# A change to a kernel

A Trainium2 kernel in raw Bass. Each change is traced through the code before it is run; then its result is given, and at the end why.

## The inputs

From the reference program:

~~~python
kernel_name = 'mk_adaln_attn_ffn_d1_seqx_r2_8c72aa'
~~~

The reference program's inputs, by name, type and shape:

~~~text
x: float32 [2, 2048, 512]
cond_1024: float32 [2, 512]
L0_cond_conv_b: float32 [512]
L0_cond_Wp: float32 [512, 128]
L0_cond_bp: float32 [128]
L0_cond_Ws: float32 [512, 64]
L0_cond_bs: float32 [64]
L0_cond_A_log: float32 [64]
L0_cond_dt_log: float32 [64]
L0_cond_Wo: float32 [64, 512]
L0_cond_bo: float32 [512]
L0_attn_ln_g: float32 [512]
L0_attn_ln_b: float32 [512]
L0_attn_W_in: float32 [512, 2048]
L0_attn_conv_w: float32 [1024, 1, 4]
L0_attn_conv_b: float32 [1024]
L0_attn_W_b: float32 [1024, 16]
L0_attn_W_c: float32 [1024, 16]
L0_attn_W_delta: float32 [1024, 1024]
L0_attn_b_delta: float32 [1024]
L0_attn_log_A: float32 [1024, 16]
L0_attn_Dp: float32 [1024]
L0_attn_W_out: float32 [1024, 512]
L0_cond2_base_layer: float32 [512, 512]
L0_cond2_w1: float32 [512, 512]
L0_cond2_b1: float32 [512]
L0_cond2_w2: float32 [512, 8192]
L0_cond2_b2: float32 [8192]
L0_cond2_ln_g: float32 [512]
L0_cond2_ln_b: float32 [512]
L0_ffn_w1: float32 [2048, 512]
L0_ffn_b1: float32 [2048]
L0_ffn_w2: float32 [512, 2048]
L0_ffn_b2: float32 [512]
~~~

## The kernel

This version passes the check below. Parts that the changes do not touch are left out, as marked.

~~~python
from contextlib import ExitStack
import concourse.bass as bass
from concourse import mybir
ALU = mybir.AluOpType
ACT = mybir.ActivationFunctionType
F32 = mybir.dt.float32
BF16 = mybir.dt.bfloat16
AX = mybir.AxisListType
P = 128
B, L, D = 2, 2048, 512
T = 256
NBLK = B * L // T
NT = T // P
KD = D // P
N0 = 64
DI = 1024
ND = DI // P
NS = 16
G = 4
# ... lines 20 to 25 stand in the diff
NY = N0 + 2
EPS = 1e-5
MAGIC = 12582912.0
CAP = 2.0 ** 40
# ... lines 30 to 38 left out
def jobs_of(k, bank):
    return [j for j in BANK if BANK[j] == bank and (k >= 1 or j not in BACK) and (0 <= k < NBLK or j not in TURN)
            and (k < NBLK - 1 or j in BACK + TURN)]
def jobs_before(job, k):
    bank = BANK[job]
    if isinstance(k, int):
        return sum(len(jobs_of(i, bank)) for i in range(-1, k)) + jobs_of(k, bank).index(job)
    mine = jobs_of(1, bank)
    first = len(jobs_of(-1, bank)) + len(jobs_of(0, bank))
    return len(mine) * k + (first - len(mine) + mine.index(job))
def wait(eng, sem, value):
    if isinstance(value, int) and value <= 0:
        return
    eng.wait_ge(sem, value)
def scan_phase(nc, V, big, s_big, vec, xT_in, w_p, w_s, w_o, w_in, w_bc, w_delta, w_out, f_w1, f_w2, c2_w1, c2_w2,
               lr_dram, x2_dram):
    ctx = ExitStack()
    with ctx:
        def sb(name, shape, dt=F32):
            return ctx.enter_context(nc.sbuf_tensor(name, shape, dt))
        def pb(name, shape, dt=F32):
            return ctx.enter_context(nc.psum_tensor(name, shape, dt))
# ... lines 61 to 66 stand in the diff
        Win = big[0][:, :].rearrange("p (k c) -> p k c", k=KD)
        Wbc = sb("Wbc", [P, ND, 2 * NS])
        Wd = big[1][:, :].rearrange("p (k c) -> p k c", k=ND)
        Wout = sb("Wout", [P, ND, D])
        nA = sb("nA", [P, ND, NS])
        ident = sb("ident", [P, P])
        half = sb("half", [P, NT + G])
# ... lines 74 to 84 left out
        zs = sb("zs", [P, 2, NT, DI])
        ln_full = sb("lnbuf", [P, 2 * 2 * T])
        lnbuf = ln_full[:, :].rearrange("p (s t) -> p s t", s=2)
        Mx = big[0][:, 0:4 * DI].rearrange("p (k c) -> p k c", k=4)
        Mz = big[0][:, 4 * DI:5 * DI]
        y0k = big[0][:, 6 * DI:6 * DI + 2 * T].rearrange("p (b t) -> p b t", b=2)
        y0r = sb("y0r", [P, NT, NY])
        y0s = sb("y0s", [P, 2, T + 3])
        xb = sb("xb", [P, 2, ND, T])
        delta = sb("delta", [P, 2, ND, T])
        bcs = st0[0:2 * NS, :]
        Bbc = sb("Bbc", [P, NS, T])
        Cbc = sb("Cbc", [P, NS, T])
# ... lines 98 to 103 stand in the diff
        chunk = [v.rearrange("p (k c) -> p k c", k=KD) for v in (
            delta[:, 0, :, :].rearrange("p a b -> p (a b)"), zs[:, 0, :, :].rearrange("p a b -> p (a b)"),
            xb[:, 0, :, :].rearrange("p a b -> p (a b)"))]
        wfree = Wtap[:, :, :, :].rearrange("p a b c -> p (a b c)")
# ... lines 108 to 114 left out
        MTk = ring[:, 1:RING, :, :].rearrange("p a b c -> p (a b c)")[:, 0:ND * 4 * NY]\
            .rearrange("p (m k n) -> p m k n", m=ND, k=4)
        cond = V[:, V_COND:V_COND + 2 * KD].rearrange("p (d b) -> p d b", b=2)
        NCH = 2 * RANK
        a_ps = [pb(f"a_ps{i}", [P, G, T]) for i in range(2)]
        work = [pb(f"work{i}", [P, 512]) for i in range(2)]
        yT_ps = pb("yT_ps", [P, NT, P])
        abank = [a_ps[i // 2][:, 2 * (i % 2):2 * (i % 2) + 2, :].rearrange("p a b -> p (a b)") for i in range(4)]
        u_full = pb("u_ps", [P, 512])
        u_ps = u_full[:, 0:T]
# ... lines 125 to 147 left out
        s_mxt = sem("s_mxt")
        s_mxs = sem("s_mxs")
        s_mxp = sem("s_mxp")
        s_mxc = sem("s_mxc")
# ... lines 152 to 157 stand in the diff
        s_dmin = sem("s_dmin")
        s_dln = sem("s_dln")
        s_delta = sem("s_delta")
        s_u = sem("s_u")
        s_bx = sem("s_bx")
        s_a = sem("s_a")
        s_scan = sem("s_scan")
        s_hc = sem("s_hc")
        s_tr = sem("s_tr")
# ... lines 167 to 182 left out
        def run_steps(eng, step):
            step(-1, 1, True, False, False)
            step(0, 0, True, False, True)
            with eng.Fori(0, (NBLK - 2) // 2) as i:
                step(2 * i + 1, 1, True, True, True)
                step(2 * i + 2, 0, True, True, True)
            step(NBLK - 1, 1, False, True, True)
            step(NBLK, 0, False, True, False)
        def delta_ready(eng, k, dt):
            eng.wait_ge(s_delta, 4 * k + dt // 2 + 1)
# ... lines 193 to 196 left out
        def _(sp):
# ... lines 198 to 203 left out
            sp.dma_start(big[0][:, :], w_in).then_inc(s_w[3], 16)
            sp.dma_start(Wbc[:, :, :], w_bc).then_inc(s_w[4], 16)
            sp.dma_start(big[1][:, :], w_delta).then_inc(s_w[5], 16)
            sp.dma_start(Wout[:, :, :], w_out).then_inc(s_w[6], 16)
            def step(k, par, front, back, scan):
                n = k + 1
                last = isinstance(k, int) and k == NBLK - 1
                if front and not (isinstance(k, int) and k == NBLK - 2):
# ... lines 212 to 214 left out
                if last:
                    sp.wait_ge(s_scan, NQ * k)
                    sp.dma_start(chunk[0], c2_w1).then_inc(s_cw1, 16)
                    sp.wait_ge(s_gate, ND * k)
                    sp.dma_start(chunk[1], c2_w2[0]).then_inc(s_chunk[0], 16)
                if back:
                    for tt in range(NT):
                        sp.wait_ge(free[BANK[f"WOUT{tt}"]], jobs_before(f"WOUT{tt}", k) + 1)
                        sp.dma_start(x2_dram[bass.ds(k - 1, 1), tt].rearrange("a p d -> (a p) d"),
# ... lines 224 to 231 stand in the diff
                    for c in range(1, NCH):
                        if c == 1:
                            sp.wait_ge(full[BANK["WOUT1"]], jobs_before("WOUT1", k) + 1)
                        if c == 2:
                            sp.wait_ge(s_h, 1)
                        if c >= 3:
# ... lines 238 to 243 stand in the diff
                        sp.wait_ge(s_rowst[i], 16 * NCH // 2)
# ... lines 245 to 252 stand in the diff
                        sp.dma_start(Bbc[:, G * g:G * g + G, :],
                                     bc_dram[bpar:bpar + 1, G * g:G * g + G, :].to_broadcast([P, G, T]))\
                            .then_inc(s_bl[g], 16)
                    def cload(g):
                        if scan:
                            sp.wait_ge(s_hc, NQ * n - NG + g + 1)
                        sp.dma_start(Cbc[:, G * g:G * g + G, :],
                                     bc_dram[bpar:bpar + 1, NS + G * g:NS + G * g + G, :].to_broadcast([P, G, T]))\
# ... lines 261 to 264 left out
            with sp.Fori(0, (NBLK - 4) // 2) as i:
                step(2 * i + 1, 1, True, True, True)
                step(2 * i + 2, 0, True, True, True)
            step(NBLK - 3, 1, True, True, True)
            step(NBLK - 2, 0, True, True, True)
            step(NBLK - 1, 1, False, True, True)
            step(NBLK, 0, False, True, False)
            sp.wait_ge(s_st[0], 16 * NBLK)
            sp.wait_ge(s_st[1], 16 * NBLK + 16)
        @block.gpsimd
        def _(pool):
            nc.gpsimd.memset(ident[:, :], 1.0).then_inc(s_zero, 1)
            nc.gpsimd.memset(half[:, 0:NT], -0.5).then_inc(s_zero, 1)
            nc.gpsimd.memset(half[:, NT:NT + G], 1.0).then_inc(s_zero, 1)
# ... lines 279 to 281 left out
            nc.gpsimd.memset(carry[:, :, :, :], 0.0).then_inc(s_zero, 1)
# ... lines 283 to 288 left out
            pool.wait_ge(s_zero, 10)
            nc.gpsimd.affine_select(out=ident[:, :], in_=ident[:, :], compare_op=ALU.is_equal, fill=0.0,
                                    base=0, pattern=[[-1, P]], channel_multiplier=1).then_inc(s_ident, 1)
            ident1 = half[:, NT:NT + G].rearrange("p (g o) -> p g o", o=1)
# ... lines 293 to 303 stand in the diff
                            nc.gpsimd.memset(ones, 1.0).then_inc(s_ones, 1)
                        if q == 5:
                            pool.wait_ge(s_cln, 4)
                            for b in range(2):
                                r = nc.gpsimd.tensor_tensor(cs[:, 1, b:b + 1], cs[:, 1, b:b + 1], half[:, 0:1],
                                                            ALU.pow)
                            r.then_inc(s_cpow, 1)
                    if not scan:
                        continue
                    if g == 0:
                        wait(pool, s_xb, 2 * k + (2 if dt >= ND // 2 else 1))
                        wait(pool, s_tr, NQ * k + NG * (dt - 2) + 1)
                        nc.gpsimd.tensor_tensor(xdp[:, dt % 2, :], xb[:, par, dt, :],
                                                V[:, V_DP + dt:V_DP + dt + 1].to_broadcast([P, T]), ALU.mult)\
                            .then_inc(s_xdp, 1)
                    pool.wait_ge(s_scan, NQ * k + q + 1)
                    h = ring[:, q % RING, :, :]
                    nc.gpsimd.tensor_tensor(carry[:, par, dt, G * g:G * g + G].rearrange("p (g o) -> p g o", o=1),
                                            h[:, :, T - 1:T], ident1, ALU.mult).then_inc(s_carry, 1)
# ... lines 323 to 325 left out
                    nc.gpsimd.tensor_tensor(h, h, Cbc[:, G * g:G * g + G, :], ALU.mult).then_inc(s_hc, 1)
            run_steps(pool, step)
        @block.scalar
        def _(act):
            act.wait_ge(s_vec, 16)
            nc.scalar.activation(sc0[0:N0, 0:2], V[0:N0, V_ALOG:V_ALOG + 2], ACT.Exp).then_inc(s_setA, 1)
            act.wait_ge(s_setD, 1)
            nc.scalar.activation(sc0[0:N0, 0:2], sc0[0:N0, 0:2], ACT.Ln, bias=1.0).then_inc(s_setA, 1)
            nc.scalar.activation(nA[:, :, :].rearrange("p a b -> p (a b)"), V[:, V_LOGA:V_LOGA + ND * NS], ACT.Exp)\
                .then_inc(s_setA, 1)
            def step(k, par, front, back, scan):
                n, fp = k + 1, 1 - par
# ... lines 338 to 340 left out
                def prj():
                    ps = take("PRJ")
                    if isinstance(k, int) and k == -1:
                        act.wait_ge(s_setD, 8)
                    nc.scalar.activation(e0[:, :], ps[0:N0, 0:T], ACT.Exp, bias=sc0[0:N0, 4:5]).then_inc(s_e0, 1)
                    wait(act, s_c0, 6 * n)
# ... lines 347 to 375 left out
                def mx_copy():
                    for m in range(ND):
                        act.wait_ge(s_mxp, m + 1)
                        nc.scalar.activation(Mx[0:NY, :, P * m:P * m + P],
                                             abank[2 + m % 2][0:NY, :].rearrange("p (k c) -> p k c", k=4), ACT.Copy)\
                            .then_inc(s_mxc, 1)
                def zcopy(j):
                    ps = take(f"Z{j}")
                    if j == 0:
                        wait(act, s_gate, ND * k)
                    nc.scalar.activation(zs[:, fp, j // 2, 512 * (j % 2):512 * (j % 2) + 512], ps[:, :], ACT.Copy)\
                        .then_inc(free[BANK[f"Z{j}"]], 1)
                def xcopy(j):
                    ps = take(f"XB{j}")
                    for m in range(2):
                        mt = 2 * j + m
                        r = nc.scalar.activation(xb[:, fp, mt, :], ps[:, T * m:T * m + T], ACT.Identity,
                                                 bias=V[:, V_CB + mt:V_CB + mt + 1])
                    r.then_inc(free[BANK[f"XB{j}"]], 1)
                def silu():
                    for j in (ND // 2 - 2, ND // 2 - 1):
                        act.wait_ge(free[BANK[f"XB{j}"]], jobs_before(f"XB{j}", k) + 1)
                    for i in range(2):
                        v = xb[:, fp, 4 * i:4 * i + 4, :].rearrange("p a b -> p (a b)")
                        nc.scalar.activation(v, v, ACT.Silu).then_inc(s_xb, 1)
                def zsilu():
                    for j in range(NT * DI // 512):
                        act.wait_ge(free[BANK[f"Z{j}"]], jobs_before(f"Z{j}", k) + 1)
                    for tt in range(NT):
                        v = zs[:, fp, tt, :]
                        r = nc.scalar.activation(v, v, ACT.Silu)
# ... lines 407 to 413 stand in the diff
                    b = k if late else n
                    if j >= 2:
                        act.wait_ge(s_delta, 4 * b + j - 1)
                    for m in range(2):
                        mt = 2 * j + m
                        bias = V[:, V_BD + mt:V_BD + mt + 1]
                        nc.scalar.activation(lnbuf[:, j % 2, T * m:T * m + T], ps[:, T * m:T * m + T], ACT.Exp,
                                             bias=bias).then_inc(s_dexp, 1)
                        r = nc.scalar.activation(delta[:, par if late else fp, mt, :], ps[:, T * m:T * m + T],
                                                 ACT.Identity, bias=bias)
                    r.then_inc(free[BANK[f"DL{j}"]], 1)
# ... lines 425 to 430 stand in the diff
                                         ps[:, :].rearrange("p (m t) -> p m t", m=2), ACT.Copy)\
                        .then_inc(free[BANK[f"GT{pair}"]], 1)
                def gelu():
                    act.wait_ge(s_h, 1)
# ... lines 435 to 438 left out
                def rowcopy(c):
                    act.wait_ge(s_row, c + 1)
                    if c < 2:
                        act.wait_ge(s_delta, 4 * NBLK)
# ... lines 443 to 450 left out
                             30: [zsilu], 32: [lambda: dexp(2, False)]}
                scan_plan = {2: [lambda: dln(2, True)], 3: [lambda: dexp(3, True)], 4: [lambda: dln(3, True)]}
                turned = {13: 0, 20: 1, 28: 2}
# ... lines 454 to 459 stand in the diff
                    for job in (scan_plan.get(q, []) if scan else []):
                        job()
                    for job in (back_plan.get(q, []) if back else []):
                        job()
                    for job in (next_plan.get(q, []) if front else []):
                        job()
                    if scan and q in turned:
                        gT(turned[q], par)
                    if isinstance(k, int) and k == NBLK - 1:
# ... lines 469 to 473 left out
                    if isinstance(k, int) and k == NBLK and q in (3, 10):
# ... lines 475 to 477 left out
                    if not scan:
                        continue
                    if g == 0:
# ... lines 481 to 490 stand in the diff
        @block.vector
        def _(dve):
            dve.wait_ge(s_setA, 1)
# ... lines 494 to 498 left out
            dve.scalar_tensor_tensor(sc0[0:N0, 2:3], sc0[0:N0, 0:1], -1.0, sc0[0:N0, 1:2], ALU.mult, ALU.mult)\
                .then_inc(s_setD, 1)
            dve.wait_ge(s_setD, 3)
            dve.tensor_scalar(sc0[0:N0, 3:4], sc0[0:N0, 2:3], 1.0, None, ALU.add).then_inc(s_setD, 1)
            dve.wait_ge(s_ident, 1)
            dve.tensor_scalar(nA[:, :, :], nA[:, :, :], -1.0, None, ALU.mult).then_inc(s_setD, 1)
            dve.wait_ge(s_w[0], 16)
            for tap in range(2):
                for d in range(KD):
                    r = dve.tensor_scalar(Wtap[:, tap, d, :], Wp[:, d, :],
                                          V[:, V_TAP + 4 * tap + d:V_TAP + 4 * tap + d + 1], None, ALU.mult)
                r.then_inc(s_setD, 1)
            dve.wait_ge(s_w[2], 16)
            dve.tensor_reduce(mark[0:N0 + 1, :], Wo[0:N0 + 1, :], AX.X, ALU.add).then_inc(s_woc, 1)
            dve.wait_ge(s_woc, 1)
            dve.tensor_scalar(sc0[0:N0 + 1, 5:6], mark[0:N0 + 1, :], 1.0 / D, None, ALU.mult).then_inc(s_woc, 1)
# ... lines 515 to 518 left out
            for d in range(KD):
                r = dve.tensor_scalar(WoTg[:, d, 0:N0 + 1], abank[0][:, P * d:P * d + N0 + 1],
                                      V[:, V_LNG + d:V_LNG + d + 1], None, ALU.mult)
            r.then_inc(s_wog, 1)
            dve.wait_ge(s_biasmm, 1)
            dve.tensor_tensor(sc0[:, 4:5], work[0][:, 0:1], V[:, V_BP:V_BP + 1], ALU.add).then_inc(s_setD, 1)
            def step(k, par, front, back, scan):
                n, fp = k + 1, 1 - par
# ... lines 527 to 529 left out
                def scan0():
# ... lines 531 to 533 left out
                    dve.scalar_tensor_tensor(e0[:, :], ps[0:N0, 0:T], sc0[0:N0, 4:5], e0[:, :],
                                             ALU.add, ALU.max).then_inc(s_c0, 1)
                    dve.wait_ge(s_c0, base + 2)
                    dve.scalar_tensor_tensor(st0[:, :], ps[0:N0, T:2 * T], V[0:N0, V_BS:V_BS + 1], e0[:, :],
                                             ALU.add, ALU.mult).then_inc(free[BANK["PRJ"]], 1)
                    dve.wait_ge(free[BANK["PRJ"]], jobs_before("PRJ", k) + 1)
                    dve.tensor_tensor_scan(st0[:, :], sc0[0:N0, 3:4].to_broadcast([N0, T]), st0[:, :], carry0[:, fp:fp + 1],
                                           ALU.mult, ALU.add).then_inc(s_c0, 1)
# ... lines 542 to 544 left out
                    dve.scalar_tensor_tensor(y0[0:N0, :], st0[:, :], sc0[0:N0, 1:2], c0[:, :],
                                             ALU.mult, ALU.mult).then_inc(s_c0, 1)
# ... lines 547 to 551 left out
                def stats():
# ... lines 553 to 562 left out
                    dve.tensor_scalar(nrm[:, 0, :], mv[:, :, 1], EPS, None, ALU.add).then_inc(s_stat, 1)
                def mx_scale():
                    for m in range(ND):
# ... lines 566 to 568 left out
                        for tap in range(4):
                            r = dve.tensor_scalar(MTk[:, m, tap, :], ps, V[:, V_CW + 4 * m + tap:V_CW + 4 * m + tap + 1],
                                                  None, ALU.mult)
# ... lines 572 to 575 left out
                def dmax(j, late):
                    dve.wait_ge(free[BANK[f"DL{j}"]], jobs_before(f"DL{j}", k - 1 if late else k) + 1)
                    dve.wait_ge(s_dln, 4 * (k if late else n) + j + 1)
                    d = delta[:, par if late else fp, 2 * j:2 * j + 2, :].rearrange("p a b -> p (a b)")
                    dve.tensor_tensor(d, d, lnbuf[:, j % 2, :], ALU.max).then_inc(s_delta, 1)
                def gate(dt, kk, gp):
                    dve.wait_ge(s_tr, NQ * kk + NG * dt + NG)
                    dve.wait_ge(s_zs, kk + 1)
                    if dt % 2 == 0 and (dt > 0 or back):
                        last = f"GT{(dt // 2 - 1) % (ND // 2)}"
                        dve.wait_ge(full[BANK[last]], jobs_before(last, k) + 1)
                    dve.tensor_tensor(gbuf[:, dt % 2, :, :], yT_ps[:, :, :], zs[:, gp, :, P * dt:P * dt + P],
                                      ALU.mult).then_inc(s_gate, 1)
                def cond_norm(part):
                    def over_d(v):
                        return v.rearrange("p (a b) -> p a b", a=1).to_broadcast([P, KD, 2])
                    if part == 0:
                        dve.wait_ge(s_csum, 1)
                        dve.tensor_scalar(cs[:, 0, :], work[0][:, 0:2], 1.0 / D, None, ALU.mult).then_inc(s_cln, 1)
# ... lines 595 to 597 left out
                        dve.tensor_tensor(ct[:, 1, :, :], ct[:, 0, :, :], ct[:, 0, :, :], ALU.mult)\
                            .then_inc(s_cln, 1)
                    elif part == 1:
                        dve.wait_ge(s_csum, 2)
                        dve.tensor_scalar(cs[:, 1, :], work[0][:, 2:4], 1.0 / D, EPS, ALU.mult, ALU.add)\
                            .then_inc(s_cln, 1)
                    else:
                        dve.wait_ge(s_cpow, 1)
                        dve.tensor_tensor(ct[:, 1, :, :], ct[:, 0, :, :], over_d(cs[:, 1, :]), ALU.mult)\
                            .then_inc(s_cln, 1)
                        dve.wait_ge(s_cln, 5)
                        for d in range(KD):
                            dve.tensor_scalar(ct[:, 2, d, :], ct[:, 1, d, :], V[:, V_L2G + d:V_L2G + d + 1],
                                              V[:, V_L2B + d:V_L2B + d + 1], ALU.mult, ALU.add).then_inc(s_cln, 1)
                def bx(q):
                    dt, g = q // NG, q % NG
                    if g == 0:
# ... lines 615 to 625 stand in the diff
                def scans(q):
# ... lines 627 to 638 stand in the diff
                scan_plan = {0: [lambda: dmin(2, True)], 2: [lambda: dmax(2, True), lambda: dmin(3, True)],
                             4: [lambda: dmax(3, True)]}
# ... lines 641 to 646 stand in the diff
                        job()
                    if isinstance(k, int) and k == NBLK - 1 and q in (3, 5, 7):
                        cond_norm((q - 3) // 2)
                    if scan:
# ... lines 651 to 654 left out
                    if back and q == 1:
                        gate(ND - 1, k - 1, fp)
                    if scan and q % NG == 1 and q > 1:
                        gate(q // NG - 1, k, par)
                    if scan:
# ... lines 660 to 662 left out
        def _(pe):
# ... lines 664 to 675 left out
            def step(k, par, front, back, scan):
                n, fp = k + 1, 1 - par
                def weights(i):
                    if isinstance(k, int) and k == -1:
                        pe.wait_ge(s_w[i], 16)
                def give(job):
                    wait(pe, free[BANK[job]], jobs_before(job, k))
# ... lines 683 to 717 left out
                def make_m():
                    weights(3)
                    pe.wait_ge(s_wog, 2)
                    for half in range(2):
                        for m in range(4 * half, 4 * half + 4):
                            for d in range(KD):
                                r = pe.matmul(abank[half][:, NY * (m % 4):NY * (m % 4) + NY], Win[:, d, P * m:P * m + P],
                                              WoTg[:, d, :], start=(d == 0), stop=(d == KD - 1))
                        r.then_inc(s_mxt, 1)
                    for c in range(2):
                        for d in range(KD):
                            r = pe.matmul(abank[2 + c][0:NY, :], WoTg[:, d, :],
                                          Win[:, d, DI + 512 * c:DI + 512 * c + 512],
                                          start=(d == 0), stop=(d == KD - 1))
                        r.then_inc(s_mz, 1)
                def turn_m():
                    for m in range(ND):
# ... lines 735 to 737 left out
                        else:
                            pe.wait_ge(s_mxc, m - 1)
# ... lines 740 to 742 left out
                def x(j, m):
                    if j == 0 and m == 0:
                        pe.wait_ge(free[BANK["YB"]], jobs_before("YB", k) + 1)
                        if isinstance(k, int) and k == -1:
                            pe.wait_ge(s_mxc, ND)
# ... lines 748 to 759 left out
                def bc():
                    ps = give("BC")
                    weights(4)
                    pe.wait_ge(s_xb, 2 * n + 2)
                    for d in range(ND):
                        r = pe.matmul(ps[0:2 * NS, 0:T], Wbc[:, d, :], xb[:, fp, d, :],
                                      start=(d == 0), stop=(d == ND - 1))
# ... lines 767 to 792 left out
                def turn_states(q, kk):
                    dt, g = q // NG, q % NG
                    if g == 0:
                        wait(pe, s_gate, ND * kk + dt)
                        pe.wait_ge(s_xdp, ND * kk + dt + 1)
# ... lines 798 to 807 left out
                def turn_gated(pair, kk):
                    ps = give(f"GT{pair}")
                    pe.wait_ge(s_gate, ND * kk + 2 * pair + 2)
# ... lines 811 to 814 left out
                def cond_sum(part):
                    if part == 0:
                        pe.wait_ge(s_ones, 1)
                        pe.wait_ge(free[0], jobs_before("DL2", NBLK - 2) + 1)
# ... lines 819 to 842 left out
                plan = {0: [("n", prj, 0), ("n", prj, 1)], 1: [("n", prj, 2)],
                        3: [("b", turn_gated, ND // 2 - 1, k - 1)], 4: [("b", wout, 0, 0)],
# ... lines 845 to 857 left out
                if isinstance(k, int) and k == 0:
                    pe.wait_ge(s_w[6], 16)
                wanted = {"b": back, "s": scan, "n": front}
                for q in range(NQ):
                    if isinstance(k, int) and k == -1 and q == 7:
                        make_m()
                    if isinstance(k, int) and k == -1 and q == 11:
# ... lines 865 to 867 left out
                    if scan and q >= 1 and q % NG == 0:
# ... lines 869 to 872 left out
                    if isinstance(k, int) and k == NBLK - 1:
# ... lines 874 to 880 left out
                    if isinstance(k, int) and k == NBLK and q in (0, 7):
                        factor_row(NCH - LATE + (q > 0))
                    if scan and q % NG:
                        turn_states(q - 1, k)
            run_steps(pe, step)
def ffn_phase(nc, V, big, s_big, x_in, x2_dram, lr_dram, c2_b2, base, b1, b2, out):
    ctx = ExitStack()
    with ctx:
        def sb(name, shape, dt=F32):
            return ctx.enter_context(nc.sbuf_tensor(name, shape, dt))
        def pb(name, shape, dt=F32):
            return ctx.enter_context(nc.psum_tensor(name, shape, dt))
        def sem(name):
            return ctx.enter_context(nc.semaphore(name))
# ... lines 895 to 905 left out
        with setup:
            def tb(name, shape, dt=F32):
                return setup.enter_context(nc.sbuf_tensor(name, shape, dt))
# ... lines 909 to 936 left out
                                        base=0, pattern=[[-1, P]], channel_multiplier=1).then_inc(z["sel"], 1)
                pool.wait_ge(z["sel"], 1)
                nc.gpsimd.tensor_copy(identb[:, :], ident[:, :]).then_inc(z["sel"], 1)
# ... lines 940 to 946 stand in the diff
                    act.wait_ge(z["q"], 3 * i + 3)
                    for c in range(NPART):
                        v = big[i][:, PART * c:PART * c + PART]
# ... lines 950 to 969 left out
            def _(dve):
                def scales(i):
                    dve.wait_ge(z["sum"], i + 1)
                    dve.tensor_scalar(mq[:, 2 + i:3 + i], psW[:, i:i + 1], 1.0 / (D * F), EPS, ALU.mult, ALU.max)\
# ... lines 974 to 976 left out
                    dve.tensor_scalar(mq[:, 6 + i:7 + i], mq[:, 2 + i:3 + i], 1.0 / 127.0, None, ALU.mult)\
                        .then_inc(z["q"], 1)
                def cut(i, c):
                    n = NPART * i + c
                    v = big[i][:, PART * c:PART * c + PART]
# ... lines 982 to 989 left out
                for b in range(2):
                    dve.tensor_tensor(lr[:, b, :, :], lr[:, b, :, :], lrb[:, :, :], ALU.add).then_inc(z["lrb"], 1)
                dve.wait_ge(s["base"], 16)
                dve.wait_ge(z["sel"], 2)
                for d in range(KD):
                    r = dve.tensor_tensor(basew[:, d, P * d:P * d + P], basew[:, d, P * d:P * d + P], ident[:, :],
                                          ALU.add)
                r.then_inc(z["eye"], 1)
                dve.wait_ge(z["eye"], 1)
                for b in range(2):
                    for d in range(KD):
                        i = KD * b + d
                        dve.wait_ge(z["lay"], i + 1)
                        dve.tensor_tensor(lay[:, b, d, :], psA[i % 2][:, :], basew[:, d, :], ALU.add)\
# ... lines 1004 to 1048 left out
        def is_tile(j):
            return not isinstance(j, int) or 0 <= j < NTILE
        def rows_of(t, j):
            return t[bass.ds(j, 1)].rearrange("a p d -> (a p) d")
        def dcount(j, p):
            return 8 * (j - p) + 16 if not isinstance(j, int) else 16 * (j // 2) + 16
        @block.sync
        def _(sp):
            def load(j, p):
                wait(sp, g["x2"], j - 1)
# ... lines 1059 to 1073 left out
        def _(pool):
            def add(j, c):
# ... lines 1076 to 1078 left out
                wait(pool, g["x2t"], j - 3)
                wait(pool, g["x2b"], j - 3)
                nc.gpsimd.tensor_tensor(x2[:, c, :], xp[:, p, :], xx[:, p, :], ALU.add).then_inc(g["x2"], 1)
            def add_b2(j, c):
                pool.wait_ge(g["x2"], j + 1)
                wait(pool, g["or"], j - 1)
                nc.gpsimd.tensor_tensor(x2b[:, c % 2, :], x2[:, c, :], b2r[:, :], ALU.add).then_inc(g["x2b"], 1)
# ... lines 1086 to 1100 left out
        def _(pe):
            def turn_x2(j, c):
                pe.wait_ge(g["x2"], j + 1)
                wait(pe, g["qhT"], 2 * (j - 3))
                wait(pe, g["x2T"], j)
# ... lines 1106 to 1108 left out
            def product_x3(j, batch):
                pe.wait_ge(g["x2T"], j + 1)
                wait(pe, g["rt"], j)
# ... lines 1112 to 1114 left out
            def turn_qa(j):
                pe.wait_ge(g["qa"], j + 1)
                wait(pe, g["qhT"], 2 * (j - 2))
# ... lines 1118 to 1120 left out
            def product_h(j):
                pe.wait_ge(g["qaT"], j + 1)
                wait(pe, g["hb"], j)
# ... lines 1124 to 1138 left out
            def product_o(j):
                wait(pe, g["or"], j)
# ... lines 1141 to 1160 left out
        def _(act):
            def turn_x2(j):
                act.wait_ge(g["x2t"], j + 1)
                wait(act, g["x3"], j)
                nc.scalar.activation(x2T[:, :, :], t_ps[:, :, :], ACT.Copy).then_inc(g["x2T"], 1)
            def step(j, c):
# ... lines 1167 to 1170 left out
                if is_tile(j + 3):
                    act.wait_ge(g["x3"], j + 4)
                    wait(act, g["p1"], 5 * (j + 2))
                    wait(act, g["sq2"], j + 1)
# ... lines 1175 to 1182 left out
                if is_tile(j + 3):
                    act.wait_ge(g["p1"], 5 * (j + 3) + 5)
                    wait(act, g["qa"], j + 3)
# ... lines 1186 to 1189 left out
                if is_tile(j + 1):
                    act.wait_ge(g["p2"], 5 * (j + 1) + 5)
                    wait(act, g["qh"], j + 1)
# ... lines 1193 to 1197 left out
        def _(dve):
            def mean_square(m, width, ssum, done, j):
                dve.wait_ge(g[ssum], j + 1)
                dve.tensor_scalar(m[:, 2:3], m[:, 0:1], 1.0 / width, EPS, ALU.mult, ALU.add).then_inc(g[done], 1)
            def factors(m, smax, done, j, wi):
# ... lines 1203 to 1205 left out
                dve.tensor_scalar(m[:, 4:5], m[:, 1:2], m[:, 3:4], 1e-5, ALU.mult, ALU.max).then_inc(g[done], 1)
                dve.wait_ge(g[done], base + 2)
                dve.reciprocal(m[:, 5:6], m[:, 4:5]).then_inc(g[done], 1)
                dve.tensor_scalar(m[:, 7:8], m[:, 4:5], mq[:, 6 + wi:7 + wi], None, ALU.mult).then_inc(g[done], 1)
                dve.wait_ge(g[done], base + 4)
                dve.tensor_scalar(m[:, 6:7], m[:, 5:6], 127.0, m[:, 3:4], ALU.mult, ALU.mult).then_inc(g[done], 1)
            def step(j, c):
                p = (c + 1) % 2
                if is_tile(j + 1):
                    dve.wait_ge(g["h"], j + 2)
                    wait(dve, g["ht"], j)
                    dve.scalar_tensor_tensor(hb[:, p, :], h_ps[:, :], m1[:, p, 7:8], b1r[:, :],
                                             ALU.mult, ALU.add).then_inc(g["hb"], 1)
                if is_tile(j + 2):
                    dve.wait_ge(g["qat"], j + 3)
                    wait(dve, g["h"], j + 2)
                    dve.tensor_copy(qaT[:, :, :], th_ps[:, 0:KD, :]).then_inc(g["qaT"], 1)
                if is_tile(j):
                    dve.wait_ge(g["ht"], j + 1)
                    wait(dve, g["qht"], 2 * j)
                    dve.tensor_scalar(qh[:, :], ht[:, :], MAGIC, 127.0, ALU.subtract, ALU.min).then_inc(g["qh"], 1)
                    for half, ps in enumerate((th_ps, t2_ps)):
                        dve.wait_ge(g["qht"], 2 * j + half + 1)
                        wait(dve, g["o"], j)
                        dve.tensor_copy(qhT[:, 8 * half:8 * half + 8, :], ps[:, :, :]).then_inc(g["qhT"], 1)
# ... lines 1231 to 1244 left out
                if is_tile(j + 3):
                    dve.wait_ge(g["rt"], j + 4)
                    wait(dve, g["qat"], j + 3)
                    dve.tensor_scalar(qa[:, :], rt[:, :], MAGIC, 127.0, ALU.subtract, ALU.min).then_inc(g["qa"], 1)
                if is_tile(j):
                    dve.wait_ge(g["o"], j + 1)
                    dve.wait_ge(g["x2b"], j + 1)
                    wait(dve, s_os[c % 2], dcount(j, c % 2) - 16)
                    dve.scalar_tensor_tensor(orow[:, c % 2, :], o_ps[:, :], m2[:, c % 2, 7:8], x2b[:, c % 2, :],
                                             ALU.mult, ALU.add).then_inc(g["or"], 1)
            run_steps(dve, step)
def build(nc, a):
    x2_dram = nc.dram_tensor("x2_rows", (NBLK, NT, P, D), F32, kind="Internal").ap()
    lr_dram = nc.dram_tensor("lr_rows", (2 * RANK, 2, D), F32, kind="Internal").ap()
    with ExitStack() as ctx:
        V = ctx.enter_context(nc.sbuf_tensor("V", [P, NV], F32))
        big = [ctx.enter_context(nc.sbuf_tensor(f"big{i}", [P, KD * F], F32)) for i in range(2)]
        s_big = [ctx.enter_context(nc.semaphore(f"s_big{i}")) for i in range(2)]
# ... lines 1263 to 1302 left out
        "f_w1": tiles(i["L0_ffn_w1"].T).reshape(P, KD * F), "f_w2": tiles(i["L0_ffn_w2"].T).reshape(P, KF * D),
# ... lines 1304 to 1314 left out
~~~

## The check

Each version is built for the chip and then run in the instruction-level simulator with its race detector on. The run must end, and the outputs must be finite and agree with the reference within bounds. A version can fail by a data race, a semaphore race, a deadlock, NaN or inf, wrong values, a read of memory that it has not written, or a refusal by the build. The simulator fills memory that was never written with NaN and refuses most reads of bytes that still belong to an earlier tile. The race detector takes semaphore waits and drains, with what follows from them, as order. Queue order serves between TensorE's matmuls and transposes, except in the row-tile case below; on another engine it does not order a compute instruction's write after an earlier compute instruction's read, whatever the distance. It also counts as data races, when nothing orders them, two engines on one PSUM bank and 32-partition quadrant, reads included; two matmuls from different row tiles of one tiling mode into one bank and quadrant; and two Pool instructions in which different Q7 cores both read or both write the same 16 partitions, the cores being counted from each operand's start partition. A wait on an engine's compute instruction covers its earlier compute instructions. Most reads of SBUF or PSUM bytes last written under another tensor's name are refused, padding included.

## Change 1, to the kernel above

~~~diff
--- before.py
+++ after.py
@@ -20,6 +20,8 @@
 NG = NS // G
 NQ = ND * NG
 RING = 4
+NCOL = NG + ND - 1
+FIRST = (29, 6)
 F = 2048
 KF = F // P
 RANK = 8
@@ -61,6 +63,7 @@
         def sem(name):
             return ctx.enter_context(nc.semaphore(name))
         bc_dram = nc.dram_tensor("bc_rows", (2, 2 * NS, T), F32, kind="Internal").ap()
+        b0_dram = nc.dram_tensor("b0_row", (2, NS), F32, kind="Internal").ap()
         Wtap = sb("Wtap", [P, 2, KD, 2 * N0])
         Ws = sb("Ws", [P, KD, N0])
         Wo = sb("Wo", [P, D])
@@ -98,6 +101,11 @@
         ring = sb("ring", [P, RING, G, T])
         Wp = ring[:, 0, 0:2, :].rearrange("p a (b c) -> p (a b) c", c=2 * N0)
         carry = sb("carry", [P, 2, ND, NS])
+        spare = big[0][:, 7 * DI:8 * DI]
+        B0 = spare[:, 0:2 * NS].rearrange("p (b s) -> p b s", b=2)
+        a0 = spare[:, 64:64 + ND // 2 * NS].rearrange("p (d s) -> p d s", s=NS)
+        u0 = spare[:, 128:128 + ND // 2]
+        first = spare[:, 256:256 + ND * NS].rearrange("p (d s) -> p d s", s=NS)
         xdp = sb("xdp", [P, 2, T])
         gbuf = sb("gbuf", [P, 2, NT, P])
         x2row = sb("x2row", [P, D])
@@ -152,6 +160,12 @@
         s_xb = sem("s_xb")
         s_zs = sem("s_zs")
         s_bcw = sem("s_bcw")
+        s_b0l = sem("s_b0l")
+        s_a0 = sem("s_a0")
+        s_a0e = sem("s_a0e")
+        s_first = sem("s_first")
+        s_col0 = sem("s_col0")
+        s_aclr = sem("s_aclr")
         s_bl = [sem(f"s_bl{g}") for g in range(NG)]
         s_cl = [sem(f"s_cl{g}") for g in range(NG)]
         s_dexp = sem("s_dexp")
@@ -224,8 +238,8 @@
                                      x2row[:, :]).then_inc(s_st[tt], 16)
                 if last:
                     sp.wait_ge(full[BANK["WOUT1"]], jobs_before("WOUT1", k) + 1)
-                    for i, w in enumerate((f_w1, f_w2)):
-                        sp.dma_start(big[i][:, :], w).then_inc(s_big[i], 16)
+                    sp.dma_start(big[0][:, 0:7 * DI], f_w1[:, 0:7 * DI]).then_inc(s_big[0], 16)
+                    sp.dma_start(big[1][:, :], f_w2).then_inc(s_big[1], 16)
                     def keep_row(c):
                         sp.wait_ge(s_rowcp, c + 1)
                         sp.dma_start(lr_dram[c], xw[:, c % 2, :]).then_inc(s_rowst[c % 2], 16)
@@ -238,6 +252,8 @@
                             sp.wait_ge(s_row, c - 2)
                             keep_row(c - 3)
                         sp.dma_start(chunk[(c + 1) % 3], c2_w2[c]).then_inc(s_chunk[c % 3], 16)
+                    sp.wait_ge(s_col0, NCOL * NBLK)
+                    sp.dma_start(big[0][:, 7 * DI:8 * DI], f_w1[:, 7 * DI:8 * DI]).then_inc(s_big[0], 16)
                     for c in range(NCH - 3, NCH):
                         keep_row(c)
                     for i in range(2):
@@ -245,8 +261,11 @@
                 if front:
                     bpar = 1 - par
                     sp.wait_ge(free[BANK["BC"]], jobs_before("BC", k) + 1)
+                    sp.dma_start(b0_dram[bpar].rearrange("(n o) -> n o", o=1), bcs[0:NS, 0:1]).then_inc(s_bcw, 16)
                     sp.dma_start(bc_dram[bpar], bcs[:, :]).then_inc(s_bcw, 16)
-                    sp.wait_ge(s_bcw, 16 * n + 16)
+                    sp.wait_ge(s_bcw, 32 * n + 32)
+                    wait(sp, s_first, 2 * n - 2)
+                    sp.dma_start(B0[:, bpar, :], b0_dram[bpar:bpar + 1, :].to_broadcast([P, NS])).then_inc(s_b0l, 16)
                     def bload(g):
                         if scan:
                             sp.wait_ge(s_bx, NQ * n - NG + g + 1)
@@ -293,11 +312,44 @@
             def rstd(n):
                 pool.wait_ge(s_stat, 2 * n + 2)
                 nc.gpsimd.tensor_tensor(nrm[:, 1, :], nrm[:, 0, :], half[:, 0:NT], ALU.pow).then_inc(s_rstd, 1)
+            def first_col(half, n, bp):
+                if half == 0:
+                    pool.wait_ge(s_b0l, 16 * n + 16)
+                pool.wait_ge(s_delta, 4 * n + 2 * half + 2)
+                pool.wait_ge(s_xb, 2 * n + half + 1)
+                wait(pool, s_first, 2 * n + half)
+                lo, hi = ND // 2 * half, ND // 2 * half + ND // 2
+                d0 = delta[:, bp, lo:hi, 0:1]
+                nc.gpsimd.tensor_tensor(a0[:, :, :], d0.to_broadcast([P, ND // 2, NS]), nA[:, lo:hi, :], ALU.mult)\
+                    .then_inc(s_a0, 1)
+                nc.gpsimd.tensor_tensor(u0[:, :].rearrange("p (d o) -> p d o", o=1), d0, xb[:, bp, lo:hi, 0:1], ALU.mult)\
+                    .then_inc(s_a0, 1)
+                wait(pool, s_col0, NCOL * (n - 1) + (NG + ND // 2 - 1 if half == 0 else NCOL))
+                pool.wait_ge(s_a0, 4 * (2 * n + half) + 2)
+                nc.gpsimd.tensor_tensor(first[:, lo:hi, :], u0[:, :].rearrange("p (d o) -> p d o", o=1)
+                                        .to_broadcast([P, ND // 2, NS]),
+                                        B0[:, bp, :].rearrange("p (d s) -> p d s", d=1).to_broadcast([P, ND // 2, NS]),
+                                        ALU.mult).then_inc(s_a0, 1)
+            def first_sum(half, n, bp):
+                lo, hi = ND // 2 * half, ND // 2 * half + ND // 2
+                pool.wait_ge(s_a0e, 2 * n + half + 1)
+                nc.gpsimd.tensor_tensor(a0[:, :, :], a0[:, :, :], carry[:, bp, lo:hi, :], ALU.mult).then_inc(s_a0, 1)
+                pool.wait_ge(s_a0, 4 * (2 * n + half) + 4)
+                nc.gpsimd.tensor_tensor(first[:, lo:hi, :], first[:, lo:hi, :], a0[:, :, :], ALU.add)\
+                    .then_inc(s_first, 1)
             def step(k, par, front, back, scan):
                 for q in range(NQ):
                     dt, g = q // NG, q % NG
                     if front and q == 8:
                         rstd(k + 1)
+                    if scan and q == FIRST[1]:
+                        first_col(1, k, par)
+                    if scan and q == FIRST[1] + 1:
+                        first_sum(1, k, par)
+                    if front and q == FIRST[0]:
+                        first_col(0, k + 1, 1 - par)
+                    if front and q == FIRST[0] + 1:
+                        first_sum(0, k + 1, 1 - par)
                     if isinstance(k, int) and k == NBLK - 1:
                         if q == 0:
                             pool.wait_ge(full[BANK["PRJ"]], jobs_before("PRJ", k - 1) + 1)
@@ -407,7 +459,7 @@
                     r.then_inc(s_zs, 1)
                 def bc():
                     ps = take("BC")
-                    wait(act, s_bcw, 16 * n)
+                    wait(act, s_bcw, 32 * n)
                     nc.scalar.activation(bcs[:, :], ps[0:2 * NS, 0:T], ACT.Copy).then_inc(free[BANK["BC"]], 1)
                 def dexp(j, late):
                     ps = take(f"DL{j}", k - 1 if late else k)
@@ -425,6 +477,10 @@
                 def dln(j, late):
                     act.wait_ge(s_dmin, 4 * (k if late else n) + j + 1)
                     nc.scalar.activation(lnbuf[:, j % 2, :], lnbuf[:, j % 2, :], ACT.Ln, bias=1.0).then_inc(s_dln, 1)
+                def first_exp(half, b):
+                    act.wait_ge(s_a0, 4 * (2 * b + half) + 1)
+                    v = a0[:, :, :].rearrange("p a b -> p (a b)")
+                    nc.scalar.activation(v, v, ACT.Exp).then_inc(s_a0e, 1)
                 def gT(pair, gp):
                     ps = take(f"GT{pair}")
                     nc.scalar.activation(xb[:, gp, 2 * pair:2 * pair + 2, :],
@@ -454,6 +510,10 @@
                 back_plan = {6: [lambda: gT(ND // 2 - 1, fp)], 9: [lambda: wout(0)], 11: [lambda: wout(1)]}
                 for q in range(NQ + 1):
                     dt, g = q // NG, q % NG
+                    if scan and q == FIRST[1] + 1:
+                        first_exp(1, k)
+                    if front and q == FIRST[0] + 1:
+                        first_exp(0, k + 1)
                     if isinstance(k, int) and k == -1 and q == 13:
                         mz_copy()
                         mx_copy()
@@ -481,10 +541,11 @@
                         delta_ready(act, k, dt)
                     if isinstance(k, int) and k == 0 and q == 0:
                         act.wait_ge(s_setD, 8)
+                        act.wait_ge(s_aclr, 3)
                     wait(act, s_scan, NQ * k + q - 1)
                     for i in range(G):
                         s = G * g + i
-                        r = nc.scalar.activation(a_ps[q % 2][:, i, :], delta[:, par, dt, :], ACT.Exp,
+                        r = nc.scalar.activation(a_ps[q % 2][:, i, 1:T], delta[:, par, dt, 1:T], ACT.Exp,
                                                  scale=nA[:, dt, s:s + 1])
                     r.then_inc(s_a, 1)
             run_steps(act, step)
@@ -615,11 +676,21 @@
                         delta_ready(dve, k, dt)
                         dve.wait_ge(s_xb, 2 * k + (2 if dt >= ND // 2 else 1))
                         wait(dve, s_bx, NQ * k + q)
-                        dve.tensor_tensor(u_ps, delta[:, par, dt, :], xb[:, par, dt, :], ALU.mult).then_inc(s_u, 1)
+                        dve.tensor_tensor(u_ps[:, 1:T], delta[:, par, dt, 1:T], xb[:, par, dt, 1:T], ALU.mult).then_inc(s_u, 1)
+                        if isinstance(k, int) and k == 0:
+                            dve.wait_ge(s_aclr, 1)
                         dve.wait_ge(s_u, ND * k + dt + 1)
                     wait(dve, s_tr, NQ * k + q + 1 - RING)
                     if dt == 0:
                         dve.wait_ge(s_bl[g], 16 * k + 16)
+                    if g == 0 and dt in (0, ND // 2):
+                        dve.wait_ge(s_first, 2 * k + (2 if dt else 1))
+                    if dt == 0:
+                        dve.tensor_copy(Bbc[:, G * g:G * g + G, 0], first[:, 0, G * g:G * g + G]).then_inc(s_col0, 1)
+                        dve.wait_ge(s_col0, NCOL * k + g + 1)
+                    elif g == 0:
+                        dve.tensor_copy(Bbc[:, :, 0], first[:, dt, :]).then_inc(s_col0, 1)
+                        dve.wait_ge(s_col0, NCOL * k + NG + dt)
                     dve.tensor_tensor(ring[:, q % RING, :, :],
                                       u_ps.rearrange("p (a t) -> p a t", a=1).to_broadcast([P, G, T]),
                                       Bbc[:, G * g:G * g + G, :], ALU.mult).then_inc(s_bx, 1)
@@ -627,12 +698,10 @@
                     dt, g = q // NG, q % NG
                     dve.wait_ge(s_a, NQ * k + q + 1)
                     dve.wait_ge(s_bx, NQ * k + q + 1)
-                    for i in range(G):
-                        s = G * g + i
-                        r = dve.tensor_tensor_scan(ring[:, q % RING, i, :], a_ps[q % 2][:, i, :],
-                                                   ring[:, q % RING, i, :], carry[:, par, dt, s:s + 1],
-                                                   ALU.mult, ALU.add)
-                    r.then_inc(s_scan, 1)
+                    dve.tensor_tensor_scan(ring[:, q % RING, :, :].rearrange("p g t -> p (g t)"),
+                                           a_ps[q % 2][:, :, :].rearrange("p g t -> p (g t)"),
+                                           ring[:, q % RING, :, :].rearrange("p g t -> p (g t)"), 0.0,
+                                           ALU.mult, ALU.add).then_inc(s_scan, 1)
                 next_plan = {4: [gates0], 5: [scan0], 8: [stats], 13: [keep_y0],
                              24: [lambda: dmin(0, False)], 25: [lambda: dmax(0, False)],
                              26: [lambda: dmin(1, False)], 27: [lambda: dmax(1, False)]}
@@ -641,6 +710,10 @@
                 for q in range(NQ):
                     if isinstance(k, int) and k == -1 and q == 12:
                         mx_scale()
+                        dve.memset(u_ps[:, 0:1], 1.0).then_inc(s_aclr, 1)
+                        dve.wait_ge(s_mxc, ND)
+                        for i in range(2):
+                            dve.memset(a_ps[i][:, :, 0:1], 0.0).then_inc(s_aclr, 1)
                     for job in (scan_plan.get(q, []) if scan else []):
                         job()
                     for job in (next_plan.get(q, []) if front else []):
@@ -940,7 +1013,7 @@
             @block.scalar
             def _(act):
                 for i, q in enumerate((q1, q2)):
-                    act.wait_ge(s_big[i], 16)
+                    act.wait_ge(s_big[i], 32 if i == 0 else 16)
                     nc.scalar.activation(q[:, :, :].rearrange("p a b -> p (a b)"), big[i][:, :], ACT.Abs,
                                          accum_out=mq[:, i:i + 1]).then_inc(z["abs"], 1)
                 for i in range(2):
~~~

### Trace

1. Hunks in order.
- Constants: NCOL = 4+8-1 = 11, FIRST = (29, 6).
- New DRAM b0_dram.
- B0, a0, u0 and first are carved from big[0] columns 7168..8191.
- Six semaphores are added.
- The f_w1 load is split in two; s_big[0] now ends at 32.
- sp stores column 0 of B and reloads it broadcast; s_bcw steps by 32.
- Pool gains first_col and first_sum; ACT gains first_exp.
- ACT exp and the DVE u product write columns 1:T only.
- DVE copies `first` into Bbc column 0, and four scans become one with initial 0.0.
- DVE memsets u_ps column 0 to 1 and a_ps column 0 to 0.
- The ffn phase waits for 32.

2. Arithmetic. At each group's column 0, a = 0 and u·B = 1·first, so the state becomes first = delta0·x0·B0 + exp(delta0·nA)·carry. That equals the old first step. The flattened scan has 1024 elements, resets at 0, 256, 512 and 768, and its first initial is 0.0. Carry is indexed by block parity, so block n uses what block n-2 left; first_sum uses `carry[:, bp, lo:hi]` with the same parity.

3. Space. B0 is 0..31, a0 64..127, u0 128..131, first 256..383 of spare. Mx ends at 4096, Mz at 5120, y0k at 6656, so none of these overlap. Win covers all of big[0]. Are its reads finished before B0 lands? sp waits for free BC; BC follows x on PE, and x follows make_m. A wait on the later PE result covers the matmuls, so yes. Other views in left-out lines cannot be judged.

4. s_col0 counts. For dt 0 there are four increments, with waits 11k+1..11k+4. For dt 1..7 there is one each, with waits 11k+4+dt, ending at 11k+11. Block 15 ends at 176 = NCOL*NBLK, which the sp wait demands. Pool overwrites the low half of first after 11(n-1)+7, which is dt 3 of block n-1. The high half waits for 11n. Both are exact.

5. Bbc column 0 is rewritten at dt ≥ 1. Can that write pass the DVE read in the preceding bx? Queue order would not serve. `wait(dve, s_bx, NQ * k + q)` in the g == 0 branch stands before the copy. At dt 0 the bytes are fresh from DMA under s_bl[g], and the copy follows that wait. The next bload waits for the last read of its group.

6. s_a0 has four increments per half.
- Block 0 half 0: a0 gives 1, u0 2, first 3, a0·carry 4.
- first_exp waits 1, the first multiply waits 2, the add waits 4.
- Block 0 half 1 runs 5..8, waits 5, 6, 8.
- A middle case, n=7 half 1, has base 60, waits 61, 62, 64.

s_a0e reaches 2n+half+1 in the same order. Reuse of a0 and u0 waits s_first 2n+half, the previous half's sum. All increments come from one engine, in queue order.

7. B0 slots. The load for n waits s_first 2n-2, the last half of block n-2, same parity. b0_dram[bpar] is overwritten at n; was the n-2 read done? Pool waited s_b0l before a0, ACT waited s_a0 for that block, and ACT's later bc increments the free semaphore sp waits on. Ordered. On s_bcw two DMAs share one semaphore, but sp waits for the full 32n+32, so a partial mix cannot pass. ACT waits 32n. A DVE wait on s_bcw in left-out lines cannot be judged. DVE has already waited s_bl for block k before its q = 5 job, which orders the st0 rewrite anyway.

8. Inputs of first_col. Half 0 needs delta tiles 0..3: dmax 0 and 1 give 4n+2. Half 1 needs 4n+4, from dmax 3 at DVE q = 4. xb needs 2n+1 and 2n+2. gT(0) overwrites xb tiles 0 and 1 at ACT q = 13, but ACT waited s_a0 at q = 7, which covers Pool's half-0 u0 read. gT(2) overwrites tiles 4 and 5 through full GT2, from gates that follow DVE's wait on s_first 2k+2. nA was written by DVE before s_delta, so Pool's read is covered.

9. Carry. Pool writes it after s_scan NQ*k+q+1, and DVE's bx waited s_first before that scan, so the write follows first_sum's read. Pool's read of block n-2's values is far behind: Pool's own s_tr waits follow PE's use of s_hc, and that covers the carry writes. Blocks 0 and 1 read the zero memset under s_zero 10.

10. Deadlock in the scan steps? Pool at q = 6 waits dmax(3), reached by DVE at q = 4 with ACT dln(3) at q = 4. ACT at q = 7 waits a0, for which Pool must finish q = 5, needing scan 5 and exp 5, both issued. Pool at q = 7 waits the Exp, which ACT issues at q = 7. At 29/30: Pool waits dmax(1) at DVE q = 27 and s_b0l; ACT at q = 30 waits a0, with exp 28 and 29 already issued. This needs ACT's bc and dln(1) before q = 30; their entries are left out, though the printed tail of the plan is at `30: [zsilu]`, and dmin(1) is at 26 and dmax(1) at 27. No cycle shows in the printed lines.

11. Memsets. a_ps column 0 is cleared after s_mxc 8, when ACT has copied all Mx blocks and, earlier in its queue, Mz. The Mx copies follow PE's turns, fed by DVE's mx_scale. DVE blocks at q = 12 while ACT goes to 13; keep_y0 at 13 comes after, and x, which waits for YB's release, follows turn_m on PE. ACT waits s_aclr 3 before its first exp, so no bank is shared unordered, and DVE's scan gets the clear through s_a. For u_ps, `dve.wait_ge(s_aclr, 1)` stands at k = 0. Later only 1:T is written, after s_bx. A left-out user of u_full cannot be judged.

12. Operand rules. The scan reads one PSUM operand, a_ps, across two contiguous banks, and the Trainium skill's advanced details page says trn2 can read multiple PSUM banks in one instruction. The other input is SBUF. PSUM writes are fp32. Pool touches only SBUF, all from partition 0. Broadcast shapes are [P,4,16] throughout. Bbc[:, :, 0] and first[:, dt, :] are both [P,16].

13. Tail. The first 7·DI of f_w1 load as before; they miss spare. The last 1·DI waits s_col0 176, after which no reader of first, a0 or B0 remains. sp reaches it after rows that all belong to step NBLK-1 (s_row 13 of 14 rows). ffn waits 32 = both DMAs. The second load cannot be skipped.

14. Weighing. No printed line leaves a fault. The riskiest access is DVE's rewrite of Bbc column 0 against its own earlier read, closed by `wait(dve, s_bx, NQ * k + q)`. The remaining risk is in left-out plan entries and other uses of u_full. The forecast is a pass.

Verdict before the run: it passes the check (chance of passing: 80 in 100).

### Result

The version passed the check. It also gave the right result on a Trainium2 chip.

## Why change 1 passed

A near version failed with a data race:

~~~text
RaceCondition: Single-core race (core 0)
READ(big0) without proper synchronization with prior op WRITE(big0) that updates s_big0 to 16, but this READ only waited on s_big0 >= 0. The prior op is SDMA packets on HWDGE queue of SP (qSPDynamicHW) engines 0,1,2,3,4,5,6,7,8,9,10,11,12,13,14,15 (#232 on engine 0).
Prior Instruction I-312 :  SP DMACopy wait:S[bank_full1]>=202 out=[dt.float32@big0_set:[[8192, 128], [1, 8192]]] in=[dt.float32@in_f_w1_set:[[8192, 128], [1, 8192]]] queue=qSPDynamicHW mode=Copy oob_is_err=True cce_op=AluOpType.bypass single_packet=False ant_dge_precooked=True  update:S[s_big0]+=16
[cut]
~~~

From that version to this one:

~~~diff
--- before.py
+++ after.py
@@ -239,6 +239,6 @@
                 if last:
                     sp.wait_ge(full[BANK["WOUT1"]], jobs_before("WOUT1", k) + 1)
-                    for i, w in enumerate((f_w1, f_w2)):
-                        sp.dma_start(big[i][:, :], w).then_inc(s_big[i], 16)
+                    sp.dma_start(big[0][:, 0:7 * DI], f_w1[:, 0:7 * DI]).then_inc(s_big[0], 16)
+                    sp.dma_start(big[1][:, :], f_w2).then_inc(s_big[1], 16)
                     def keep_row(c):
                         sp.wait_ge(s_rowcp, c + 1)
@@ -253,4 +253,6 @@
                             keep_row(c - 3)
                         sp.dma_start(chunk[(c + 1) % 3], c2_w2[c]).then_inc(s_chunk[c % 3], 16)
+                    sp.wait_ge(s_col0, NCOL * NBLK)
+                    sp.dma_start(big[0][:, 7 * DI:8 * DI], f_w1[:, 7 * DI:8 * DI]).then_inc(s_big[0], 16)
                     for c in range(NCH - 3, NCH):
                         keep_row(c)
@@ -1012,5 +1014,5 @@
             def _(act):
                 for i, q in enumerate((q1, q2)):
-                    act.wait_ge(s_big[i], 16)
+                    act.wait_ge(s_big[i], 32 if i == 0 else 16)
                     nc.scalar.activation(q[:, :, :].rearrange("p a b -> p (a b)"), big[i][:, :], ACT.Abs,
                                          accum_out=mq[:, i:i + 1]).then_inc(z["abs"], 1)
~~~

The easiest break is the tail of the scan phase. `spare = big[0][:, 7 * DI:8 * DI]` holds `B0`, `a0`, `u0` and `first`, and DVE still copies `first` for the last block up to dt 7, while SP is already refilling `big[0]` with `f_w1` in step `NBLK - 1`.

The near version sent all 8192 columns once `full[BANK["WOUT1"]]` was reached. That counter does not cover the readers of `spare` that come later in the last block. Its message names this DMA (`[1, 8192]`) and a READ of `big0` that waited only on `s_big0 >= 0`. The reader is cut off; it is likely a DVE copy, a Pool product or ACT's Exp on `spare`, and the read was reported against the earlier DMA write.

This version sends columns 0 to 7167 there, which miss `spare`. The last 1024 go after `sp.wait_ge(s_col0, NCOL * NBLK)`: 11 × 16 = 176, the very last copy of `first`. That copy follows `s_first` 32, which covers Pool's and ACT's work on `a0`, `u0` and `B0`. Two DMAs now raise `s_big[0]`, so the ffn read waits for 32.

The deciding rule, from the message and the check, is that a DMA write and an engine's read of the same bytes need semaphore waits or drains, with what follows from them, as order between them; here the refill must come after the last reader of the scratch. The code supplies it.

The trace in hindsight. The forecast was right. Step 13 decided it: the first part misses `spare`, and the wait of 176 covers every reader. Step 14 ranked the Bbc column 0 rewrite as riskiest; the near run failed at the place step 13 closed.
Step 10 is false in a detail: "the printed tail of the plan is at `30: [zsilu]`"; the last printed entry is at 32, `dexp(2, False)`. Nothing depends on it.
Recounted and right: 176, the 11(n-1)+7 wait, s_a0 waits 61, 62, 64, and s_first 2n-2. "13 of 14 rows" in step 13 rests on `LATE`, whose value is left out; NCH is 16.
The result settles the doubts left open in steps 3, 7, 10 and 11 on unseen views, `s_bcw` waits, plan entries and users of `u_full`.

To carry over. When new scratch is carved from a buffer that a later phase refills by DMA, check that the refill of those columns waits on the last reader of the scratch, and that the consumer's wait counts every part of a split load.
